# Order of work inside a VectorE pipeline slot of the fused attention and mixture-of-experts kernel: position of the score-maximum reductions

A Trainium2 kernel in raw Bass, reviewed for correctness before it was run.

## The reference

~~~python
import numpy as np
import jax
import jax.numpy as jnp
def _softmax(x, axis=-1):
    return jax.nn.softmax(x, axis=axis)
def _gelu(x):
    return jax.nn.gelu(x, approximate=True)
def _silu(x):
    return jax.nn.silu(x)
def _sigmoid(x):
    return jax.nn.sigmoid(x)
def _layernorm(x, axis=-1, eps=1e-05):
    m = jnp.mean(x, axis=axis, keepdims=True)
    v = jnp.var(x, axis=axis, keepdims=True)
    return (x - m) / jnp.sqrt(v + eps)
def _scatter_add(tgt, idx, src, axis=0):
    return tgt.at[idx].add(src)
def _segment_sum(src, seg, n):
    return jax.ops.segment_sum(src, seg, n)
kernel_name = 'mk_xattn_ffn_d1_seqx_r4_0c28ee'
def setup_inputs(seed: int=0):
    np.random.seed(seed)
    _w = jnp.asarray
    def _rec_inputs():
        import jax
        import jax.numpy as jnp
        _rk = jax.random.key(seed)
        x = -0.0002928 + 1 * jax.random.normal(jax.random.fold_in(_rk, 1), (8, 256, 256), jnp.float32)
        _lenS = 256 - jax.random.randint(jax.random.fold_in(_rk, 7), (8,), 0, max(1, 256 // 4) + 1, jnp.int32)
        _lenS2 = 256 - jax.random.randint(jax.random.fold_in(_rk, 8), (8,), 0, max(1, 256 // 4) + 1, jnp.int32)
        _ctx_1024P = jax.random.normal(jax.random.fold_in(_rk, 11), (8, 16, 256), jnp.float32)
        _ctx_1024c = jax.random.dirichlet(jax.random.fold_in(_rk, 511), 0.3 * jnp.ones((16,), jnp.float32), (8, 256))
        _ctx_1024t = jnp.einsum('bsk,bkd->bsd', _ctx_1024c, _ctx_1024P)
        _ctx_1024t = _ctx_1024t * jax.lax.rsqrt(jnp.mean(jnp.square(_ctx_1024t)) + 1e-12) * 0.953939
        ctx_1024 = -1.39393e-06 + 0.999914 * (_ctx_1024t + 0.3 * jax.random.normal(jax.random.fold_in(_rk, 611), (8, 256, 256), jnp.float32))
        return (x, ctx_1024)
    x, ctx_1024 = _rec_inputs()
    def _L0_xattn_setup():
        import jax, jax.numpy as jnp
        import numpy as np
        DIM = 256
        NUM_HEADS = 16
        HEAD_DIM = DIM // NUM_HEADS
        key = jax.random.key(seed)
        ks = jax.random.split(key, 11)
        B, N, C = (2, 512, DIM)
        s = 1.0 / np.sqrt(C)
        inp = {'q': jax.random.normal(ks[0], (B, N, C), jnp.float32), 'k': jax.random.normal(ks[1], (B, N, C), jnp.float32), 'v': jax.random.normal(ks[2], (B, N, C), jnp.float32), 'Wq': jax.random.normal(ks[3], (C, C), jnp.float32) * s, 'bq': jnp.zeros((C,), jnp.float32), 'Wk': jax.random.normal(ks[4], (C, C), jnp.float32) * s, 'bk': jnp.zeros((C,), jnp.float32), 'Wv': jax.random.normal(ks[5], (C, C), jnp.float32) * s, 'bv': jnp.zeros((C,), jnp.float32), 'Wo': jax.random.normal(ks[6], (C, C), jnp.float32) * s, 'bo': jnp.zeros((C,), jnp.float32)}
        return inp
    _L0_xattn_all = _L0_xattn_setup()
    _L0_xattn_in = {k: v for k, v in _L0_xattn_all.items() if k in ('Wq', 'bq', 'Wk', 'bk', 'Wv', 'bv', 'Wo', 'bo')}
    del _L0_xattn_all
    def _L0_ffn_setup():
        import jax, jax.numpy as jnp
        import numpy as np
        B, S, H, M, E, K = (4, 512, 256, 1024, 8, 2)
        key = jax.random.key(seed)
        ks = jax.random.split(key, 6)
        x = jax.random.normal(ks[0], (B, S, H), dtype=jnp.float32)
        Wr = jax.random.normal(ks[1], (E, H), dtype=jnp.float32) * (1.0 / np.sqrt(H))
        W1 = jax.random.normal(ks[2], (E, M, H), dtype=jnp.float32) * np.sqrt(2.0 / (H + M))
        b1 = jax.random.normal(ks[3], (E, M), dtype=jnp.float32) * 1e-06
        W2 = jax.random.normal(ks[4], (E, H, M), dtype=jnp.float32) * np.sqrt(2.0 / (H + M))
        b2 = jax.random.normal(ks[5], (E, H), dtype=jnp.float32) * 1e-06
        return {'x': x, 'Wr': Wr, 'W1': W1, 'b1': b1, 'W2': W2, 'b2': b2}
    _L0_ffn_all = _L0_ffn_setup()
    _L0_ffn_in = {k: v for k, v in _L0_ffn_all.items() if k in ('Wr', 'W1', 'b1', 'W2', 'b2')}
    del _L0_ffn_all
    return {'x': x, 'ctx_1024': ctx_1024, 'L0_xattn_Wq': _L0_xattn_in['Wq'], 'L0_xattn_bq': _L0_xattn_in['bq'], 'L0_xattn_Wk': _L0_xattn_in['Wk'], 'L0_xattn_bk': _L0_xattn_in['bk'], 'L0_xattn_Wv': _L0_xattn_in['Wv'], 'L0_xattn_bv': _L0_xattn_in['bv'], 'L0_xattn_Wo': _L0_xattn_in['Wo'], 'L0_xattn_bo': _L0_xattn_in['bo'], 'L0_ffn_Wr': _L0_ffn_in['Wr'], 'L0_ffn_W1': _L0_ffn_in['W1'], 'L0_ffn_b1': _L0_ffn_in['b1'], 'L0_ffn_W2': _L0_ffn_in['W2'], 'L0_ffn_b2': _L0_ffn_in['b2']}
def reference(x, ctx_1024, L0_xattn_Wq, L0_xattn_bq, L0_xattn_Wk, L0_xattn_bk, L0_xattn_Wv, L0_xattn_bv, L0_xattn_Wo, L0_xattn_bo, L0_ffn_Wr, L0_ffn_W1, L0_ffn_b1, L0_ffn_W2, L0_ffn_b2):
    import jax
    import jax.numpy as jnp
    def _L0_xattn_ref(q, k, v, Wq, bq, Wk, bk, Wv, bv, Wo, bo):
        import jax, jax.numpy as jnp
        import numpy as np
        DIM = 256
        NUM_HEADS = 16
        HEAD_DIM = DIM // NUM_HEADS
        B, Nq, C = q.shape
        Nkv = k.shape[1]
        H, D = (NUM_HEADS, HEAD_DIM)
        qh = (q @ Wq.T + bq).reshape(B, Nq, H, D).transpose(0, 2, 1, 3)
        kh = (k @ Wk.T + bk).reshape(B, Nkv, H, D).transpose(0, 2, 1, 3)
        vh = (v @ Wv.T + bv).reshape(B, Nkv, H, D).transpose(0, 2, 1, 3)
        scale = D ** (-0.5)
        attn = jax.nn.softmax(jnp.einsum('bhqd,bhkd->bhqk', qh, kh) * scale, axis=-1)
        out = jnp.einsum('bhqk,bhkd->bhqd', attn, vh)
        out = out.transpose(0, 2, 1, 3).reshape(B, Nq, C)
        return out @ Wo.T + bo
    def _L0_ffn_ref(x, Wr, W1, b1, W2, b2):
        import jax, jax.numpy as jnp
        import numpy as np
        B, S, H, M, E, K = (4, 512, 256, 1024, 8, 2)
        logits = jnp.einsum('bsh,eh->bse', x, Wr)
        probs = jax.nn.softmax(logits, axis=-1)
        top_v, top_i = jax.lax.top_k(probs, K)
        top_v = top_v / jnp.sum(top_v, axis=-1, keepdims=True)
        out = jnp.zeros_like(x)
        for e in range(E):
            w_e = jnp.sum(jnp.where(top_i == e, top_v, 0.0), axis=-1)
            h = jnp.einsum('bsh,mh->bsm', x, W1[e]) + b1[e]
            h = jax.nn.gelu(h, approximate=False)
            y = jnp.einsum('bsm,hm->bsh', h, W2[e]) + b2[e]
            out = out + y * w_e[..., None]
        return out
    x = x + _L0_xattn_ref(_layernorm(x, axis=-1), ctx_1024, ctx_1024, L0_xattn_Wq, L0_xattn_bq, L0_xattn_Wk, L0_xattn_bk, L0_xattn_Wv, L0_xattn_bv, L0_xattn_Wo, L0_xattn_bo)
    x = x + _L0_ffn_ref(_layernorm(x, axis=-1), L0_ffn_Wr, L0_ffn_W1, L0_ffn_b1, L0_ffn_W2, L0_ffn_b2)
    return x
_drawn_inputs = setup_inputs
def setup_inputs(seed=0):
    import zlib
    import numpy as np
    out = dict(_drawn_inputs(seed))
    spreads = {'L0_xattn_bq': (0.0, 0.1),
     'L0_xattn_bk': (0.0, 0.1),
     'L0_xattn_bv': (0.0, 0.1),
     'L0_xattn_bo': (0.0, 0.1)}
    factors = {}
    for name, (base, spread) in spreads.items():
        noise = np.random.default_rng([zlib.crc32(name.encode()), seed]).standard_normal(out[name].shape)
        drawn = base * np.exp(spread * noise) if base else spread * noise
        out[name] = jnp.asarray(drawn.astype(out[name].dtype))
    for name, factor in factors.items():
        out[name] = (out[name] * factor).astype(out[name].dtype)
    return out
~~~

## The kernel before

This version passed the check below.

Parts that the change does not touch are left out, as marked.

~~~python
import concourse.bass as bass
from concourse import mybir
from contextlib import ExitStack
B, N, C = 8, 256, 256
H = 16
D = C // H
E, M = 8, 1024
P = 128
KC = C // P
JT = N // P
MC = M // P
TOK = B * N
PAIRS = TOK * 2
NT = PAIRS // P + E - 1
REG = TOK + P
HR = 64
R3 = 3 * D
VW = D + 2
OW = D + 1
ROW = 272
R_ID, R_W = C, C + 1
EPS = 1e-5
XS, WS, HS = 1024.0, 512.0, 8.0
EW = 2 * 2 * KC * M
W2 = 2 * KC * M
CH = 1024
NCH = 2 * KC * M // CH
PRE = 6
LAG_ST, LAG_PV = 4, 6
SLOTS = H
W_SLOTS = (6, 8, 10, 12)
VR = 4
ON_DVE = (0, 5, 10)
LN2, ROUTE = 5, 11
STEPS = B + 4
def cross_attention_moe(nc, x, ctxT, wqT, wkT, wvT, woT, bqkv, bo, wrT, w12, b1, b2, out):
    fp32, fp16, bf16 = mybir.dt.float32, mybir.dt.float16, mybir.dt.bfloat16
    i32, u32 = mybir.dt.int32, mybir.dt.uint32
    ALU, ACT, X = mybir.AluOpType, mybir.ActivationFunctionType, mybir.AxisListType.X
    ds = bass.ds
    q_st = nc.dram_tensor("q_stacked", (B, H, HR, N), fp16, kind="Internal").ap()
    k_st = nc.dram_tensor("k_stacked", (B, H, HR, N), fp16, kind="Internal").ap()
    routed = nc.dram_tensor("routed_rows", (E * REG + P, ROW), fp32, kind="Internal").ap()
    acc = nc.dram_tensor("accumulated", (TOK + P, C), fp32, kind="Internal").ap()
    with ExitStack() as ctx:
        def sb(name, shape, dt=fp32):
            return ctx.enter_context(nc.sbuf_tensor(name, shape, dt))
        Wx = sb("expert_weights", [P, E, EW], fp16)
        spare = Wx[:, PRE:E, :].rearrange("p e w -> p (e w)")
        NQ = 3 * H * N
        NV = VR * JT * H * VW
        Qs = spare[:, 0:NQ].rearrange("p (r h n) -> p r h n", r=3, h=H)
        Vh = spare[:, NQ:NQ + NV].rearrange("p (r j h d) -> p r j h d", r=VR, j=JT, h=H)
        AREA = 10240
# ... lines 55 to 70 left out
        VAT = a.at
# ... lines 72 to 106 left out
        base = sb("next_row", [P, E])
        mx = sb("maxima", [P, 2 * JT * (H // 2)])
        mrow = sb("minus_max_rows", [2 * JT * (H // 2), P], fp16)
        minus_half = sb("minus_half", [P, JT])
# ... lines 111 to 142 left out
        half_bank = [ctx.enter_context(nc.psum_tensor(f"banks{i}", [P, 1024], fp32)) for i in range(2)]
        bank = [half_bank[i // 2][:, (i % 2) * 512:(i % 2 + 1) * 512] for i in range(4)]
        bank += [ctx.enter_context(nc.psum_tensor(f"bank{i}", [P, 512], fp32)) for i in range(4, 8)]
        up_b = [half_bank[g][:, :].rearrange("p (m s n) -> p m s n", s=2, n=P) for g in range(2)]
        S_b = [bank[i][:, :].rearrange("p (j n) -> p j n", j=JT) for i in (0, 1)]
        T_b = [bank[i][:, :].rearrange("p (j n) -> p j n", j=JT) for i in (2, 3)]
        O_b = [bank[i][:, 0:JT * 4 * OW].rearrange("p (j h d) -> p j h d", j=JT, h=4) for i in (4, 5)]
        J_b = [bank[6], bank[7]]
        def semaphore(name):
            return ctx.enter_context(nc.semaphore(name))
        s_acc_pad_out, s_b1_in, s_b2_in, s_base_set, s_bo_in, s_both_hot, s_bqkv_in = (
            semaphore(n) for n in ("acc_pad_out", "b1_in", "b2_in", "base_set", "bo_in", "both_hot", "bqkv_in"))
        s_const_set, s_consts, s_ctx_in, s_down_mm, s_exp_done, s_exp_gap, s_gap, s_gelu_done = (
            semaphore(n) for n in ("const_set", "consts", "ctx_in", "down_mm", "exp_done", "exp_gap", "gap", "gelu_done"))
        s_h_high, s_h_split, s_iotas, s_k_back, s_k_mm, s_k_out, s_k_high, s_k_split = (
            semaphore(n) for n in ("h_high", "h_split", "iotas", "k_back", "k_mm", "k_out", "k_high", "k_split"))
        s_ln1_steps, s_ln2_steps, s_logit_mm, s_logit_read, s_maxT_mm, s_maxT_read, s_max_done, s_max_row_in = (
            semaphore(n) for n in ("ln1_steps", "ln2_steps", "logit_mm", "logit_read", "maxT_mm", "maxT_read", "max_done", "max_row_in"))
        s_meta_in, s_oT_mm, s_oT_read, s_o_read, s_out, s_p_low, s_pad_made, s_pad_out = (
            semaphore(n) for n in ("meta_in", "oT_mm", "oT_read", "o_read", "out", "p_low", "pad_made", "pad_out"))
        s_pad_zero, s_pair_rows, s_pair_weight, s_pos_f, s_pv_mm, s_q_back, s_q_mm, s_q_out = (
            semaphore(n) for n in ("pad_zero", "pair_rows", "pair_weight", "pos_f", "pv_mm", "q_back", "q_mm", "q_out"))
        s_q_high, s_q_split, s_q_zero_out, s_q_zero, s_k_ones, s_v_ones, s_rows_zero, s_p_low_v, s_rank_mm, s_rank_read, s_route_steps = (
            semaphore(n) for n in ("q_high", "q_split", "q_zero_out", "q_zero", "k_ones", "v_ones", "rows_zero", "p_low_v", "rank_mm", "rank_read", "route_steps"))
        s_router_split, s_rowT_mm, s_rowT_read, s_row_parts, s_rows_in, s_rstd, s_rstd2, s_rstd2_base = (
            semaphore(n) for n in ("router_split", "rowT_mm", "rowT_read", "row_parts", "rows_in", "rstd", "rstd2", "rstd2_base"))
        s_rstd_base, s_s_mm, s_scattered, s_st_mm, s_summed, s_sums_inverted, s_table, s_table_const = (
            semaphore(n) for n in ("rstd_base", "s_mm", "scattered", "st_mm", "summed", "sums_inverted", "table", "table_const"))
        s_table_steps, s_tile_T_mm, s_tile_T_read, s_up_mm, s_v_high, s_v_mm, s_v_split = (
            semaphore(n) for n in ("table_steps", "tile_T_mm", "tile_T_read", "up_mm", "v_high", "v_mm", "v_split"))
        s_w_high, s_w_low, s_wk_in, s_wo_in, s_wq_in, s_wr_in, s_wv_in, s_x1_mm = (
            semaphore(n) for n in ("w_high", "w_low", "wk_in", "wo_in", "wq_in", "wr_in", "wv_in", "x1_mm"))
        s_x1_out, s_x1_read, s_xT_mm, s_xT_read, s_x_in, s_x_res_bias, s_x_res_in, s_xn_done = (
            semaphore(n) for n in ("x1_out", "x1_read", "xT_mm", "xT_read", "x_in", "x_res_bias", "x_res_in", "xn_done"))
        s_y_high, s_y_read, s_y_weighted, s_up_read, s_h_low = (
            semaphore(n) for n in ("y_high", "y_read", "y_weighted", "up_read", "h_low"))
        s_w_in = [semaphore(f"w_in{i}") for i in range(2)]
# ... lines 180 to 236 left out
        def _(sp):
# ... lines 238 to 266 left out
            def step(t, static):
                b_a, b_s, b_c, b_d, b_e = stages(t, static)
                e = expert_of(t, static)
                if b_a is not None and (not static or b_a > 0):
# ... lines 271 to 367 left out
        def _(pe):
            mm = nc.tensor.matmul
            def attend_scores(b, h):
# ... lines 371 to 373 left out
                if due(H * b + h - 1):
                    pe.wait_ge(s_max_done, H * b + h - 1)
                for j in range(JT):
                    last = mm(S_b[h % 2][:, j, :], Qs[:, ds(b % 3, 1), h, j * P:(j + 1) * P],
                              Ks[:, ds(b % 3, 1), h // 2, :], start=True, stop=True)
                last.then_inc(s_s_mm, 1)
            def attend_scores_T(b, h):
                if h == 0:
# ... lines 382 to 431 left out
            def step(t, static):
                b_a, b_s, b_c, b_d, b_e = stages(t, static)
                for i in range(SLOTS):
                    if b_a is not None:
# ... lines 436 to 439 left out
                    if b_c is not None and i == 0:
                        if before := bank_user_before("maxT", t, static):
                            pe.wait_ge(*before)
                        pe.wait_ge(s_max_done, H * (b_c + 1))
                        nc.tensor.transpose(J_b[bank_of("maxT")][0:32, 0:P], mx[:, :], id32[:, :]).then_inc(
                            s_maxT_mm, 1)
                    if b_a is not None and i == 2:
                        pe.wait_ge(s_wv_in, 16)
# ... lines 448 to 471 left out
                    if b_d is not None:
# ... lines 473 to 485 left out
                        if i == 15:
# ... lines 487 to 496 left out
                            last.then_inc(s_logit_mm, 1)
                    if b_s is not None:
                        attend_scores(b_s, i)
                    b, h = head_at(i, LAG_ST, b_c, b_d)
                    if b is not None:
# ... lines 502 to 582 left out
        def _(act):
            A = nc.scalar.activation
# ... lines 585 to 594 left out
            def step(t, static):
                b_a, b_s, b_c, b_d, b_e = stages(t, static)
                e = expert_of(t, static)
                for i in range(SLOTS):
# ... lines 599 to 623 left out
                    if b_c is not None and i == 0:
                        act.wait_ge(s_maxT_mm, b_c + 1)
                        if due(64 * b_c):
                            act.wait_ge(s_max_row_in, 64 * b_c)
# ... lines 628 to 640 left out
                    if b_d is not None:
                        if i == 7:
                            act.wait_ge(s_oT_mm, b_d + 1)
                            act.wait_ge(s_bqkv_in, 16)
                            if due(b_d):
                                act.wait_ge(s_x1_mm, b_d)
                            ps = J_b[bank_of("oT")][:, :].rearrange("p (k n) -> p k n", k=KC)
                            for k in range(KC):
                                last = A(oT[:, k, :], ps[:, k, :], ACT.Identity, bias=bqkv_s[:, 2 * KC + k:2 * KC + k + 1])
                            last.then_inc(s_oT_read, 1)
                        if i == 14:
                            act.wait_ge(s_rowT_mm, b_d + 1)
                            if due(b_d):
                                act.wait_ge(s_logit_mm, b_d)
                            ps = J_b[bank_of("rowT")][:, :].bitcast(fp16).rearrange("p (j s n) -> p j s n", j=JT, s=4)
                            A(xt2[:, :, :, :], ps, ACT.Copy).then_inc(s_rowT_read, 1)
                    b, h = head_at(i, LAG_ST, b_c, b_d)
                    if b is not None:
                        act.wait_ge(s_st_mm, H * b + h + 1)
                        if due(H * b + h - 3):
                            act.wait_ge(s_pv_mm, H * b + h - 3)
                        A(Pe[:, h % 4, :, :], T_b[h % 2], ACT.Exp, scale=float(D) ** -0.5).then_inc(s_exp_done, 1)
                    if e is not None and i in W_SLOTS:
                        if static and t == STEPS - 2 and i == W_SLOTS[0]:
                            act.wait_ge(s_pv_mm, H * B)
                        w_high(e, W_SLOTS.index(i))
            pipeline(act, step)
            for c in range(NCH):
                w_high(E - 1, c)
            def copy_T(t, p):
                act.wait_ge(s_tile_T_mm, t + 1)
                if due(2 * (t - 1)):
                    act.wait_ge(s_up_mm, 2 * (t - 1))
                ps = bank[6][:, 0:2 * P].bitcast(fp16).rearrange("p (s n) -> p s n", s=2 * KC)
                A(xT[:, p, :, :], ps, ACT.Copy).then_inc(s_tile_T_read, 1)
            def hidden_low(t, p):
                for g in range(2):
                    act.wait_ge(s_up_mm, 2 * t + g + 1)
                    if due(2 * (t - 2) + g + 1):
                        act.wait_ge(s_h_split, 2 * (t - 2) + g + 1)
                    A(h32[:, p, 4 * g:4 * g + 4, :], up_b[g][:, :, 1, :], ACT.Copy).then_inc(s_h_low, 1)
            def gelu(t, p):
                e = act.value_load(te_i[0:1, ds(t, 1)], min_val=0, max_val=E - 1)
                for m in range(MC):
                    if m % 4 == 0:
                        act.wait_ge(s_up_read, 2 * t + m // 4 + 1)
                    A(h32[:, p, m, :], h32[:, p, m, :], ACT.Gelu, bias=b1_s[:, ds(e * MC + m, 1)],
                      scale=1 / (XS * WS)).then_inc(s_gelu_done, 1)
            act.wait_ge(s_table, 3)
            act.wait_ge(s_b1_in, 16)
            copy_T(0, 0)
            hidden_low(0, 0)
            copy_T(1, 1)
            gelu(0, 0)
            hidden_low(1, 1)
            copy_T(2, 0)
            gelu(1, 1)
            hidden_low(2, 0)
            copy_T(3, 1)
            gelu(2, 0)
            with act.Fori(3, NT - 2, 2) as t:
                hidden_low(t, 1)
                copy_T(t + 1, 0)
                gelu(t, 1)
                hidden_low(t + 1, 0)
                copy_T(t + 2, 1)
                gelu(t + 1, 0)
            hidden_low(NT - 2, 1)
            copy_T(NT - 1, 0)
            gelu(NT - 2, 1)
            hidden_low(NT - 1, 0)
            gelu(NT - 1, 0)
        @block.vector
        def _(dve):
            V = nc.vector
            V.memset(pad[:, :], 0.0).then_inc(s_pad_zero, 1)
            dve.wait_ge(s_pad_zero, 1)
            dve.wait_ge(s_iotas, 4)
            V.tensor_scalar(pad[:, R_ID:R_ID + 1].bitcast(i32), tok[:, 0:1], TOK, None, ALU.add).then_inc(s_pad_made, 2)
            V.memset(Ks, 1.0).then_inc(s_k_ones, 1)
            V.memset(Vh[:, :, :, :, D:D + 1], 1.0).then_inc(s_v_ones, 1)
            V.memset(rows[:, :, R_W + E:ROW], 0.0).then_inc(s_rows_zero, 1)
            V.memset(one8[:, :], 1.0).then_inc(s_table_const, 1)
            def split_router():
                dve.wait_ge(s_wr_in, 16)
                V.tensor_scalar(wr[:, 0, :, :], wr32[:, :, :], WS, None, ALU.mult).then_inc(s_router_split, 1)
                dve.wait_ge(s_router_split, 1)
                V.scalar_tensor_tensor(out=wr[:, 1, :, :], in0=wr32[:, :, :], scalar=WS, in1=wr[:, 0, :, :],
                                       op0=ALU.mult, op1=ALU.subtract).then_inc(s_router_split, 1)
            def w_low(e, c):
                n = NCH * e + c
                dve.wait_ge(s_w_high, n + 1)
                hi, lo = halves(e, c)
                V.scalar_tensor_tensor(out=lo, in0=staged(c, hi), scalar=WS, in1=hi,
                                       op0=ALU.mult, op1=ALU.subtract).then_inc(s_w_low, 1)
            def low_T(name, dst, first, high, b):
                dve.wait_ge(high, b + 1)
                ps = J_b[bank_of(name)][:, :].rearrange("p (c n) -> p c n", c=KC)
                for c in range(KC):
                    last = V.scalar_tensor_tensor(out=dst[:, 1, c, :], in0=ps[:, c, :], scalar=bqkv_s[:, first + c:first + c + 1],
                                                  in1=dst[:, 0, c, :], op0=ALU.add, op1=ALU.subtract)
                return last
            def norm_stats(src, st, m, steps, before):
                for j in range(JT):
                    last = V.bn_stats(st[:, j, :], src[:, j, :])
                last.then_inc(steps, 1)
                dve.wait_ge(steps, apart(dve, before + 1))
                for j in range(JT):
                    last = V.bn_aggr(m[:, j, :], st[:, j, :])
                last.then_inc(steps, 1)
            def step(t, static):
                b_a, b_s, b_c, b_d, b_e = stages(t, static)
                e = expert_of(t, static)
                for i in range(SLOTS):
                    if b_e is not None:
                        if i == 0:
                            dve.wait_ge(s_logit_mm, b_e + 1)
                            V.tensor_scalar(lg[:, :, :], J_b[bank_of("logit")][:, 0:JT * E].rearrange(
                                "p (j e) -> p j e", j=JT), 1 / (XS * WS), None, ALU.mult).then_inc(s_logit_read, 1)
                            dve.wait_ge(s_logit_read, apart(dve, b_e + 1))
                            for j in range(JT):
                                last = V.max(top[:, j, :], lg[:, j, :])
                            last.then_inc(s_route_steps, 1)
                            dve.wait_ge(s_route_steps, apart(dve, ROUTE * b_e + 1))
                            for j in range(JT):
                                last = V.max_index(topi[:, j, :], top[:, j, :], lg[:, j, :])
                            last.then_inc(s_route_steps, 1)
                            if due(b_e):
                                dve.wait_ge(s_exp_gap, b_e)
                            V.tensor_tensor(gap[:, :], top[:, :, 1], top[:, :, 0], ALU.subtract).then_inc(s_gap, 1)
                            dve.wait_ge(s_route_steps, ROUTE * b_e + 2)
                            V.tensor_copy(topf[:, :, :], topi[:, :, 0:2]).then_inc(s_route_steps, 1)
                            dve.wait_ge(s_route_steps, ROUTE * b_e + 3)
                            V.tensor_tensor(
                                hot[:, :, :, :], expert_no[:, :].unsqueeze(1).unsqueeze(1).broadcast_to([P, JT, 2, E]),
                                topf[:, :, :].unsqueeze(3).broadcast_to([P, JT, 2, E]), ALU.is_equal).then_inc(s_route_steps, 1)
                            dve.wait_ge(s_route_steps, ROUTE * b_e + 4)
                            if due(b_e):
                                dve.wait_ge(s_rank_mm, b_e)
                            V.tensor_tensor(both[:, :, :], hot[:, :, 0, :], hot[:, :, 1, :], ALU.add).then_inc(
                                s_both_hot, 1)
                        if i == 2:
                            dve.wait_ge(s_exp_gap, b_e + 1)
                            V.tensor_scalar(den[:, :], eg[:, :], 1.0, None, ALU.add).then_inc(s_route_steps, 1)
                            dve.wait_ge(s_route_steps, ROUTE * b_e + 5)
                            V.reciprocal(wt[:, :, 0], den[:, :]).then_inc(s_route_steps, 1)
                            dve.wait_ge(s_route_steps, ROUTE * b_e + 6)
                            V.tensor_tensor(wt[:, :, 1], wt[:, :, 0], eg[:, :], ALU.mult).then_inc(s_pair_weight, 1)
                            dve.wait_ge(s_pair_weight, b_e + 1)
                            V.tensor_tensor(hw[:, :, :, :], hot[:, :, :, :],
                                                      wt[:, :, :].unsqueeze(3).broadcast_to([P, JT, 2, E]), ALU.mult).then_inc(s_route_steps, 1)
                            dve.wait_ge(s_route_steps, ROUTE * b_e + 7)
                            V.tensor_tensor(rows[:, :, R_W:R_W + E], hw[:, :, 0, :], hw[:, :, 1, :], ALU.add).then_inc(s_route_steps, 1)
                            V.tensor_copy(rows[:, :, R_ID].bitcast(i32), tok[:, ds(b_e * JT, JT)]).then_inc(s_route_steps, 1)
                        if i == 4:
                            dve.wait_ge(s_rank_mm, b_e + 1)
                            if due(b_e):
                                dve.wait_ge(s_rank_read, b_e)
                            ps = J_b[bank_of("rank")]
                            V.tensor_tensor(pos8[:, :, :], ps[:, 0:JT * E].rearrange("p (j e) -> p j e", j=JT),
                                                      base[:, :].unsqueeze(1).broadcast_to([P, JT, E]), ALU.add).then_inc(s_route_steps, 1)
                            dve.wait_ge(s_route_steps, ROUTE * b_e + 10)
                            V.tensor_tensor(base[:, :], ps[:, JT * E:(JT + 1) * E], base[:, :], ALU.add).then_inc(
                                s_rank_read, 1)
                            V.tensor_tensor(hp[:, :, :, :], hot[:, :, :, :],
                                                      pos8[:, :, :].unsqueeze(2).broadcast_to([P, JT, 2, E]), ALU.mult).then_inc(s_route_steps, 1)
                            dve.wait_ge(s_route_steps, ROUTE * b_e + 11)
                            V.tensor_reduce(posf[:, :], hp[:, :, :, :].rearrange("p j k e -> p (j k) e"), X,
                                            ALU.add).then_inc(s_pos_f, 1)
                            dve.wait_ge(s_pos_f, b_e + 1)
                            if due(64 * b_e):
                                dve.wait_ge(s_scattered, 64 * b_e)
                            V.tensor_copy(pos[:, :], posf[:, :]).then_inc(s_pair_rows, 1)
                    if b_a is not None:
                        if i == 0:
                            dve.wait_ge(s_x_in, 16 * (b_a + 1))
                            if due(2 * b_a):
                                dve.wait_ge(s_xn_done, 2 * b_a)
                            norm_stats(x_in, stats, mv, s_ln1_steps, 2 * b_a)
                        if i == 1:
                            low_T("k", k16, KC, s_k_high, b_a).then_inc(s_k_split, 1)
                        if i == 2:
                            dve.wait_ge(s_rstd, b_a + 1)
                            if due(b_a):
                                dve.wait_ge(s_xT_mm, b_a)
                            for j in range(JT):
                                V.tensor_scalar(xn[:, j, :], x_in[:, j, :], mv[:, j, 0:1], rstd[:, j:j + 1],
                                                ALU.subtract, ALU.mult).then_inc(s_xn_done, 1)
                        if i == 3:
                            dve.wait_ge(s_v_high, b_a + 1)
                            r = ds(b_a % VR, 1)
                            V.tensor_tensor(Vl[:, r, :, :, :].rearrange("p r j h d -> p (r j) h d"),
                                            J_b[bank_of("v")][:, :].rearrange("p (j h d) -> p j h d", j=JT, h=H),
                                            Vh[:, r, :, :, 0:D].rearrange("p r j h d -> p (r j) h d"),
                                            ALU.subtract).then_inc(s_v_split, 1)
                        if i == 7:
                            low_T("q", q16, 0, s_q_high, b_a).then_inc(s_q_split, 1)
                    if b_d is not None:
                        if i == 9:
                            dve.wait_ge(s_x1_mm, b_d + 1)
                            dve.wait_ge(s_x_res_bias, b_d + 1)
                            if due(16 * b_d):
                                dve.wait_ge(s_x1_out, 16 * b_d)
                            if due(LN2 * b_d):
                                dve.wait_ge(s_ln2_steps, LN2 * b_d)
                            V.tensor_tensor(x1[:, :, :], J_b[bank_of("x1")][:, :].rearrange("p (j c) -> p j c", j=JT),
                                            x_res[:, :, :], ALU.add).then_inc(s_x1_read, 1)
                            dve.wait_ge(s_x1_read, b_d + 1)
                            norm_stats(x1, stats2, mv2, s_ln2_steps, LN2 * b_d)
                        if i == 11:
                            dve.wait_ge(s_rstd2, b_d + 1)
                            if due(b_d):
                                dve.wait_ge(s_row_parts, b_d)
                            for j in range(JT):
                                V.tensor_scalar(xn2[:, j, :], x1[:, j, :], mv2[:, j, 0:1], rstd2[:, j:j + 1],
                                                ALU.subtract, ALU.mult).then_inc(s_ln2_steps, 1)
                            dve.wait_ge(s_ln2_steps, LN2 * b_d + 4)
                            if due(64 * b_d):
                                dve.wait_ge(s_scattered, 64 * b_d)
                            dve.wait_ge(s_rows_zero, 1)
                            V.tensor_scalar(rows16[:, :, 0:C], xn2[:, :, :], XS, None, ALU.mult).then_inc(
                                s_ln2_steps, 1)
                            dve.wait_ge(s_ln2_steps, LN2 * b_d + 5)
                            V.scalar_tensor_tensor(out=rows16[:, :, C:2 * C], in0=xn2[:, :, :], scalar=XS,
                                                   in1=rows16[:, :, 0:C], op0=ALU.mult, op1=ALU.subtract).then_inc(
                                s_row_parts, 1)
                    if e is not None and i - 1 in W_SLOTS:
                        w_low(e, W_SLOTS.index(i - 1))
                    if b_s is not None:
                        dve.wait_ge(s_s_mm, H * b_s + i + 1)
                        if i == 0:
                            if due(b_s):
                                dve.wait_ge(s_maxT_mm, b_s)
                        V.tensor_reduce(mx[:, :].rearrange("p (s j h) -> p s j h", s=2, j=JT)[:, i % 2, :, i // 2],
                                        S_b[i % 2], X, ALU.max).then_inc(s_max_done, 1)
                    b, h = head_at(i, LAG_ST, b_c, b_d)
                    if b is not None and h in ON_DVE:
                        dve.wait_ge(s_exp_done, H * b + h + 1)
                        p_low(V, h).then_inc(s_p_low_v, 1)
                    b, h = head_at(i, LAG_PV, b_c, b_d)
                    if b is not None and h % 4 == 3:
                        g = h // 4
                        dve.wait_ge(s_pv_mm, H * b + 4 * g + 4)
                        if due(4 * b + g):
                            dve.wait_ge(s_o_read, 4 * b + g)
                        V.reciprocal(rsum[:, :, :], O_b[g % 2][:, :, :, D]).then_inc(s_sums_inverted, 1)
                        dve.wait_ge(s_sums_inverted, 4 * b + g + 1)
                        if g == 0:
                            if due(b):
                                dve.wait_ge(s_oT_mm, b)
                        V.tensor_tensor(o_n[:, :, g * 4 * D:(g + 1) * 4 * D].rearrange("p j (h d) -> p j h d", h=4),
                                        O_b[g % 2][:, :, :, 0:D],
                                        rsum[:, :, :].unsqueeze(3).broadcast_to([P, JT, 4, D]), ALU.mult).then_inc(
                            s_o_read, 1)
                    if static and t == 0 and i == 6:
                        split_router()
            dve.wait_ge(s_iotas, 4)
            V.tensor_copy(base[:, :], region[:, :]).then_inc(s_base_set, 1)
            dve.wait_ge(s_base_set, 1)
            pipeline(dve, step)
            dve.wait_ge(s_rank_read, B)
            dve.wait_ge(s_table_const, 1)
            V.tensor_copy(pad_at[:, :], base[0:1, :]).then_inc(s_table, 1)
            V.scalar_tensor_tensor(out=tni[:, 0, :], in0=base[0:1, :], scalar=float(P - 1), in1=region[0:1, :],
                                        op0=ALU.add, op1=ALU.subtract).then_inc(s_table_steps, 1)
            dve.wait_ge(s_table_steps, 1)
            V.tensor_scalar(tni[:, 1, :], tni[:, 0, :], 7, None, ALU.arith_shift_right).then_inc(s_table_steps, 1)
            dve.wait_ge(s_table_steps, 2)
            V.tensor_copy(tn[:, :], tni[:, 1, :]).then_inc(s_table_steps, 1)
            dve.wait_ge(s_table_steps, 3)
            V.tensor_tensor_scan(tcum[:, :], one8[:, :], tn[:, :], 0.0, ALU.mult, ALU.add).then_inc(s_table_steps, 1)
            dve.wait_ge(s_table_steps, 4)
            V.tensor_tensor(tle[:, :, :], tcum[:, :].unsqueeze(1).broadcast_to([1, NT, E]),
                                 tix[:, :].unsqueeze(2).broadcast_to([1, NT, E]), ALU.is_le).then_inc(s_table_steps, 1)
            dve.wait_ge(s_table_steps, 5)
            V.tensor_reduce(tex[:, :], tle[:, :, :], X, ALU.add).then_inc(s_table_steps, 1)
            dve.wait_ge(s_table_steps, 6)
            V.tensor_tensor(tlx[:, :, :], tle[:, :, :], tn[:, :].unsqueeze(1).broadcast_to([1, NT, E]), ALU.mult).then_inc(s_table_steps, 1)
            dve.wait_ge(s_table_steps, 7)
            V.tensor_reduce(tskip[:, :], tlx[:, :, :], X, ALU.add).then_inc(s_table_steps, 1)
            dve.wait_ge(s_table_steps, 8)
            V.tensor_tensor(trow[:, :], tix[:, :], tskip[:, :], ALU.subtract).then_inc(s_table_steps, 1)
            dve.wait_ge(s_table_steps, 9)
            V.tensor_scalar(trow[:, :], trow[:, :], float(P), None, ALU.mult).then_inc(s_table_steps, 1)
            dve.wait_ge(s_table_steps, 10)
            V.scalar_tensor_tensor(out=trow[:, :], in0=tex[:, :], scalar=float(REG), in1=trow[:, :],
                                        op0=ALU.mult, op1=ALU.add).then_inc(s_table_steps, 1)
            dve.wait_ge(s_table_steps, 11)
            V.tensor_scalar(tr_i[:, :], trow[:, :], float(E * REG), None, ALU.min).then_inc(s_table, 1)
            V.tensor_scalar(te_i[:, :], tex[:, :], float(E - 1), None, ALU.min).then_inc(s_table, 1)
            dve.wait_ge(s_table, 3)
            for c in range(NCH):
                w_low(E - 1, c)
            def sum_hidden(t, p):
                for g in range(2):
                    dve.wait_ge(s_h_low, 2 * t + g + 1)
                    h = h32[:, p, 4 * g:4 * g + 4, :]
                    V.tensor_tensor(h, up_b[g][:, :, 0, :], h, ALU.add).then_inc(s_up_read, 1)
            def split_hidden(t, p):
                for g in range(2):
                    m = slice(4 * g, 4 * g + 4)
                    dve.wait_ge(s_gelu_done, MC * t + 4 * g + 4)
                    if g == 0:
                        if due(t - 1):
                            dve.wait_ge(s_down_mm, t - 1)
                    V.tensor_scalar(hh[:, p, m, :], h32[:, p, m, :], HS, None, ALU.mult).then_inc(s_h_high, 1)
                    dve.wait_ge(s_h_high, 2 * t + g + 1)
                    V.scalar_tensor_tensor(out=hl[:, p, m, :], in0=h32[:, p, m, :], scalar=HS, in1=hh[:, p, m, :],
                                           op0=ALU.mult, op1=ALU.subtract).then_inc(s_h_split, 1)
            def weigh(t, p):
                e = dve.value_load(te_i[0:1, ds(t, 1)], min_val=0, max_val=E - 1)
                dve.wait_ge(s_down_mm, t + 1)
                if due(t):
                    dve.wait_ge(s_y_weighted, t)
                V.scalar_tensor_tensor(out=y[:, 2, :], in0=bank[4 + p][:, 0:C], scalar=1 / (HS * WS),
                                       in1=b2_bc[:, ds(e, 1), :].rearrange("p e c -> p (e c)"),
                                       op0=ALU.mult, op1=ALU.add).then_inc(s_y_high, 1)
                dve.wait_ge(s_y_high, t + 1)
                V.scalar_tensor_tensor(out=y[:, 2, :], in0=bank[4 + p][:, C:2 * C], scalar=1 / (HS * WS), in1=y[:, 2, :],
                                       op0=ALU.mult, op1=ALU.add).then_inc(s_y_read, 1)
                dve.wait_ge(s_y_read, t + 1)
                dve.wait_ge(s_meta_in, 16 * (t + 1))
                if due(16 * (t - 1)):
                    dve.wait_ge(s_summed, 16 * (t - 1))
                V.tensor_scalar(y[:, p, :], y[:, 2, :], meta[:, p, ds(e + 1, 1)], None, ALU.mult).then_inc(
                    s_y_weighted, 1)
            dve.wait_ge(s_b2_in, 16)
            sum_hidden(0, 0)
            split_hidden(0, 0)
            sum_hidden(1, 1)
            weigh(0, 0)
            split_hidden(1, 1)
            sum_hidden(2, 0)
            weigh(1, 1)
            split_hidden(2, 0)
            with dve.Fori(3, NT - 2, 2) as t:
                sum_hidden(t, 1)
                weigh(t - 1, 0)
                split_hidden(t, 1)
                sum_hidden(t + 1, 0)
                weigh(t, 1)
                split_hidden(t + 1, 0)
            sum_hidden(NT - 2, 1)
            weigh(NT - 3, 0)
            split_hidden(NT - 2, 1)
            sum_hidden(NT - 1, 0)
            weigh(NT - 2, 1)
            split_hidden(NT - 1, 0)
            weigh(NT - 1, 0)
        @block.gpsimd
        def _(pool):
            G = nc.gpsimd
# ... lines 993 to 1015 left out
            def step(t, static):
                b_a, b_s, b_c, b_d, b_e = stages(t, static)
                for i in range(SLOTS):
                    if b_a is not None and i == 0:
# ... lines 1020 to 1061 left out
_ARGS = ["x", "ctxT", "wqT", "wkT", "wvT", "woT", "bqkv", "bo", "wrT", "w12", "b1", "b2"]
def kernel(x, ctx_1024, L0_xattn_Wq, L0_xattn_bq, L0_xattn_Wk, L0_xattn_bk, L0_xattn_Wv, L0_xattn_bv, L0_xattn_Wo,
# ... lines 1064 to 1088 left out
    args = [nc.dram_tensor(f"in_{n}", arrays[n].shape, mybir.dt.from_np(arrays[n].dtype), kind="ExternalInput").ap()
            for n in _ARGS]
    res = nc.dram_tensor("out_x", (B, N, C), mybir.dt.float32, kind="ExternalOutput").ap()
# ... lines 1092 to 1095 left out
~~~

## The change

The attention phase is a software pipeline of 16 slots per step. In each slot TensorE computes one head's scores into one of two PSUM banks, and VectorE reduces them to row maxima in `mx`. TensorE needs that reduction before it can reuse the score bank, so the change makes it the first VectorE work of every slot, ahead of routing, layer norm, residual splits and weight splitting. Waits, operands and increments keep their form; only the place within the slot changes.

~~~diff
--- before.py
+++ after.py
@@ -751,8 +751,15 @@
             def step(t, static):
                 b_a, b_s, b_c, b_d, b_e = stages(t, static)
                 e = expert_of(t, static)
                 for i in range(SLOTS):
+                    if b_s is not None:
+                        dve.wait_ge(s_s_mm, H * b_s + i + 1)
+                        if i == 0:
+                            if due(b_s):
+                                dve.wait_ge(s_maxT_mm, b_s)
+                        V.tensor_reduce(mx[:, :].rearrange("p (s j h) -> p s j h", s=2, j=JT)[:, i % 2, :, i // 2],
+                                        S_b[i % 2], X, ALU.max).then_inc(s_max_done, 1)
                     if b_e is not None:
                         if i == 0:
                             dve.wait_ge(s_logit_mm, b_e + 1)
                             V.tensor_scalar(lg[:, :, :], J_b[bank_of("logit")][:, 0:JT * E].rearrange(
@@ -865,15 +872,8 @@
                                                    in1=rows16[:, :, 0:C], op0=ALU.mult, op1=ALU.subtract).then_inc(
                                 s_row_parts, 1)
                     if e is not None and i - 1 in W_SLOTS:
                         w_low(e, W_SLOTS.index(i - 1))
-                    if b_s is not None:
-                        dve.wait_ge(s_s_mm, H * b_s + i + 1)
-                        if i == 0:
-                            if due(b_s):
-                                dve.wait_ge(s_maxT_mm, b_s)
-                        V.tensor_reduce(mx[:, :].rearrange("p (s j h) -> p s j h", s=2, j=JT)[:, i % 2, :, i // 2],
-                                        S_b[i % 2], X, ALU.max).then_inc(s_max_done, 1)
                     b, h = head_at(i, LAG_ST, b_c, b_d)
                     if b is not None and h in ON_DVE:
                         dve.wait_ge(s_exp_done, H * b + h + 1)
                         p_low(V, h).then_inc(s_p_low_v, 1)
~~~

## The check

The check is the build for the chip, then a run in the instruction-level simulator with its race detector on. The run must end, and the outputs must be finite and agree with the reference within bounds. The ways it can end:

A. it passes
B. a data race: two accesses to the same memory (SBUF, PSUM or DRAM) that nothing orders, a PSUM bank conflict among them
C. a semaphore race: a wait that different increments can meet, or an increment or clear that is not ordered with a wait and can change what the wait sees
D. deadlock or hang: instructions wait on each other for ever, whether the build finds the cycle, the simulator stops, or the run times out
E. NaN or inf turns up in an output or on the way
F. wrong values: finite, but they differ from the reference by more than the check allows
G. a read of memory that was never written or still holds another tile's data, or an access out of bounds
H. the build refuses the kernel: no space, an operand or instruction that the hardware rules do not allow, or a check of the builder such as low-precision accumulation
I. the chip stops the program with an error

## The review, before the run

The instruction and its semaphores are unchanged, so the question is what VectorE now postpones while it waits for `s_s_mm`.

**Stages.** `STEPS = B + 4` and the `head_at` use imply b_a=t, b_s=t-1, b_c=t-2, b_d=t-3, b_e=t-4. All five are live from t=4 to t=7.

**Counts.** `s_max_done` and `s_s_mm` still advance by 16 per batch, one per slot, in the same order. Safe.

**Score banks.** `attend_scores` waits for `s_max_done >= H*b+h-1`, which is the reduction two heads earlier on the same bank. The reduction waits for `H*b_s+i+1`. Safe from races and PSUM collisions.

**`mx`.** The overwrite at i==0 still follows `dve.wait_ge(s_maxT_mm, b_s)`. The transpose waits for `s_max_done >= H*(b_c+1)`, complete by slot 15 of the previous step. No race.

**Probability path.** `p_low` runs at lag 4 and PV at lag 6, so PV depends on an earlier VectorE slot. The `O_b` normalisation stays at the end of the slot. Safe.

**New blocking edge.** VectorE slot i now does nothing until TensorE has issued the scores of slot i. TensorE issues them after its projections, `maxT`, and the b_d work of that slot. None of that earlier work may therefore need a result from the same VectorE slot.

- k: read by VectorE in slot 1; the `v` matmul that can reuse a bank comes in slot 2. Plausibly safe.
- v, q, x1: their VectorE reads are at 3, 7 and 9, and those of v and q appear to trail their producers by one slot. Later bank users probably wait on an earlier VectorE slot, though some TensorE lines are hidden.
- rank: its VectorE read is in slot 4 and needs `both_hot` from slot 0. This is safe if the rank matmul is in slots 1 to 4 and the next user of its bank comes in a later slot.
- logit: TensorE writes it in slot 15, and VectorE reads it in slot 0 of the **next** step, as b_e work. This is the least trustworthy place.

**Slot 0 with numbers.** Only two shared banks exist, `J_b = [bank[6], bank[7]]`. `logit` is the last job of a step, so one bank still holds unread logits when slot 0 begins.

TensorE has a `b_a` block just before `maxT`. With VectorE's k read in slot 1, that block is almost certainly the k projection at i==0. The k result is not released until VectorE slot 1, so k and `maxT` cannot share a bank; even the old order would have hung. One of them must take the logit bank. The visible guard is `if before := bank_user_before("maxT", t, static): pe.wait_ge(*before)`. Alternating ten users k, maxT, v, rank, xT, q, oT, x1, rowT, logit gives `maxT` the logit bank.

At t=4:
- TensorE waits for `s_logit_read >= 1` before `maxT`, or before k, which comes earlier still. `attend_scores(3, 0)` lies behind that wait.
- VectorE, at the top of slot 0, waits for `s_s_mm >= 16*3+1 = 49`. The count is 48 after three batches. It then also needs `s_maxT_mm >= 3`, where the count is 2.
- The only increment of `s_logit_read` is VectorE's `tensor_scalar` into `lg`, now below that wait.

This is a closed cycle of two in-order engines. In the old order `lg` was read first, needing only `s_logit_mm >= 1` from the previous step, which released TensorE. Steps 0 to 3 do not show the cycle because b_e is absent.

**Remaining doubt.** `bank_of`, `bank_user_before` and the k slot are hidden. If k ran in slot 1 and took the logit bank, with `maxT` on the rowT bank, the change would be safe.

**Others.** Arithmetic, shapes and dtypes are unchanged, so wrong values, NaN or a build refusal for operands are unlikely.

A 10%, B 2%, C 2%, D 84%, E 0.5%, F 0.5%, G 0.5%, H 0.5%, I 0%.

Forecast: D

## The result

The version deadlocked.

~~~text
DeadlockException: Deadlock detected!
simulate(): machine quiescent with 5 timeline(s) still parked — deadlock:
  core 0 I-7325: parked on SemWait { wait: SyncWait { sync_type: semaphore, id: 167, ant_name: Some("s_mm"), wait_mode: sem_ge_reg, wait_value: None, wait_reg: Some("DVE_tmp_7322") }, receive_overhead_ns: 11 }
  core 0 I-8473: parked on SemWait { wait: SyncWait { sync_type: semaphore, id: 123, ant_name: Some("ln1_steps"), wait_mode: sem_ge_reg, wait_value: None, wait_reg: Some("Pool_tmp_8468") }, receive_overhead_ns: 8 }
  core 0 I-8787: parked on SemWait { wait: SyncWait { sync_type: semaphore, id: 122, ant_name: Some("k_split"), wait_mode: sem_ge_reg, wait_value: None, wait_reg: Some("SP_tmp_258") }, receive_overhead_ns: 0 }
  core 0 I-8840: parked on SemWait { wait: SyncWait { sync_type: semaphore, id: 126, ant_name: Some("logit_read"), wait_mode: sem_ge_reg, wait_value: None, wait_reg: Some("PE_tmp_1490") }, receive_overhead_ns: 12 }
  core 0 I-9269: parked on SemWait { wait: SyncWait { sync_type: semaphore, id: 127, ant_name: Some("maxT_mm"), wait_mode: sem_ge_reg, wait_value: None, wait_reg: Some("Activation_tmp_6080") }, receive_overhead_ns: 4 }
  Core 0: PE waits for DVE, DVE waits for PE.
  The program has branches, so an instruction said to be still to come may never run.
  Core 0: PE is stuck at I-8840 (FusedRegOps, just before kernel.py:444): logit_read (Sem126) is 0 and must be >= 1. DVE I-7330 (TensorScalarPtr, kernel.py:765) would add 1, but comes 3 instructions after I-7325, where DVE is stuck; 4 more instructions would add to it.
  Core 0: DVE is stuck at I-7325 (EventSemaphore, just before kernel.py:760): s_mm (Sem167) is 48 and must be >= 49. PE I-1534 (Matmult, kernel.py:377) would add 1, but comes 9 instructions after I-8840, where PE is stuck; 31 more instructions would add to it.
  Core 0: ACT is stuck at I-9269 (FusedRegOps, just before kernel.py:628): maxT_mm (Sem127) is 2 and must be >= 3. PE I-1503 (Matmult, kernel.py:444) would add 1, but comes 1 instruction after I-8840, where PE is stuck; 2 more instructions would add to it.
  Core 0: PL is stuck at I-8473 (EventSemaphore, just before kernel.py:1013): ln1_steps (Sem123) is 8 and must be >= 10. DVE I-7369 (BNStats, kernel.py:745) would add 1, but comes 22 instructions after I-7325, where DVE is stuck; 1 more instruction would add to it.
  Core 0: SP is stuck at I-8787 (FusedRegOps, just before kernel.py:289): k_split (Sem122) is 4 and must be >= 5. DVE I-7382 (TensorScalarPtr, kernel.py:740) would add 1, but comes 30 instructions after I-7325, where DVE is stuck.
~~~

## The repair

A later version passed the same check. Against the failing version:

~~~diff
--- before.py
+++ after.py
@@ -742,29 +742,31 @@
                 return last
             def norm_stats(src, st, m, steps, before):
                 for j in range(JT):
                     last = V.bn_stats(st[:, j, :], src[:, j, :])
                 last.then_inc(steps, 1)
                 dve.wait_ge(steps, apart(dve, before + 1))
                 for j in range(JT):
                     last = V.bn_aggr(m[:, j, :], st[:, j, :])
                 last.then_inc(steps, 1)
+            def head_maxima(b, i):
+                dve.wait_ge(s_s_mm, H * b + i + 1)
+                if i == 0:
+                    if due(b):
+                        dve.wait_ge(s_maxT_mm, b)
+                V.tensor_reduce(mx[:, :].rearrange("p (s j h) -> p s j h", s=2, j=JT)[:, i % 2, :, i // 2],
+                                S_b[i % 2], X, ALU.max).then_inc(s_max_done, 1)
             def step(t, static):
                 b_a, b_s, b_c, b_d, b_e = stages(t, static)
                 e = expert_of(t, static)
                 for i in range(SLOTS):
-                    if b_s is not None:
-                        dve.wait_ge(s_s_mm, H * b_s + i + 1)
-                        if i == 0:
-                            if due(b_s):
-                                dve.wait_ge(s_maxT_mm, b_s)
-                        V.tensor_reduce(mx[:, :].rearrange("p (s j h) -> p s j h", s=2, j=JT)[:, i % 2, :, i // 2],
-                                        S_b[i % 2], X, ALU.max).then_inc(s_max_done, 1)
+                    if b_s is not None and i > 0:
+                        head_maxima(b_s, i)
                     if b_e is not None:
                         if i == 0:
                             dve.wait_ge(s_logit_mm, b_e + 1)
                             V.tensor_scalar(lg[:, :, :], J_b[bank_of("logit")][:, 0:JT * E].rearrange(
                                 "p (j e) -> p j e", j=JT), 1 / (XS * WS), None, ALU.mult).then_inc(s_logit_read, 1)
                             dve.wait_ge(s_logit_read, apart(dve, b_e + 1))
                             for j in range(JT):
                                 last = V.max(top[:, j, :], lg[:, j, :])
                             last.then_inc(s_route_steps, 1)
@@ -867,18 +869,20 @@
                             dve.wait_ge(s_rows_zero, 1)
                             V.tensor_scalar(rows16[:, :, 0:C], xn2[:, :, :], XS, None, ALU.mult).then_inc(
                                 s_ln2_steps, 1)
                             dve.wait_ge(s_ln2_steps, LN2 * b_d + 5)
                             V.scalar_tensor_tensor(out=rows16[:, :, C:2 * C], in0=xn2[:, :, :], scalar=XS,
                                                    in1=rows16[:, :, 0:C], op0=ALU.mult, op1=ALU.subtract).then_inc(
                                 s_row_parts, 1)
                     if e is not None and i - 1 in W_SLOTS:
                         w_low(e, W_SLOTS.index(i - 1))
+                    if b_s is not None and i == 0:
+                        head_maxima(b_s, i)
                     b, h = head_at(i, LAG_ST, b_c, b_d)
                     if b is not None and h in ON_DVE:
                         dve.wait_ge(s_exp_done, H * b + h + 1)
                         p_low(V, h).then_inc(s_p_low_v, 1)
                     b, h = head_at(i, LAG_PV, b_c, b_d)
                     if b is not None and h % 4 == 3:
                         g = h // 4
                         dve.wait_ge(s_pv_mm, H * b + 4 * g + 4)
                         if due(4 * b + g):
~~~

## Which parts matter

Each of these was run through the same check:

- only the part of the repair at lines 751 to 751 (from `def step(t, static):`) of the failing version: deadlocked, as before
- the repair without its part at lines 755 to 761 (from `if b_s is not None:`) of the failing version: failed with a data race ("PsumBankConflict: PSUM bank conflict (core 0): PE WRITE(banks0) and the earlier DVE READ(banks0) both use PSUM bank 0, partitions 0-31, and nothing orders them: the earlier instruction is DVE instruction #35 and engine PE is only synchronized with DVE instructions through #34. Two engines may not access one 2048-byte PSUM bank within the same 32-partition quadrant at the same time, reads included and whether or not their bytes overlap (here partitions 0-127 on DVE and 0-127 on PE): the bank is one single-ported RAM per partition and the hardware does not")
- the repair without its part at lines 876 to 876 (from `b, h = head_at(i, LAG_ST, b_c, b_d)`) of the failing version: deadlocked, as before

## Why

The fault is the place of one wait in VectorE's in-order stream. After the change, slot 0 of a step begins with `dve.wait_ge(s_s_mm, H * b_s + i + 1)`. Below it in the same slot stands the `tensor_scalar` into `lg`, whose `.then_inc(s_logit_read, 1)` tells TensorE that the logits have left their PSUM bank.

The counts fix the trip. `s_mm` must be 49 = 16*3+0+1, so `b_s` is 3 and `i` is 0. `logit_read` must be 1, so the logits are those of batch 0. `maxT_mm` must be 3, so `b_c` is 2. `k_split` must be 5, so `b_a` is 4. Every one of these belongs to step t=4, and all but `k_split`, which VectorE raises in slot 1, to its slot 0.

**Code order on TensorE, slot 0.**
1. `if before := bank_user_before("maxT", t, static): pe.wait_ge(*before)`. The tool shows this wait to be on `logit_read`, so `maxT` takes the bank that still holds the logits.
2. The `maxT` transpose, at kernel.py:444.
3. `attend_scores(b_s, i)`, whose last matmul raises `s_mm` to 49.

**Code order on VectorE, slot 0, failing version.**
1. The wait for `s_mm` >= 49. The count is 48 after three batches.
2. `dve.wait_ge(s_maxT_mm, b_s)`, which needs 3 where the count is 2.
3. The reduction at kernel.py:760.
4. The read of the logits at kernel.py:765, which alone makes `logit_read` 1.

TensorE is held at its item 1 and needs VectorE's item 4. VectorE is held at its item 1 and needs TensorE's item 3. Neither can move. Steps 0 to 3 pass because the first logits are written in slot 15 of step 3.

The other three parked engines only follow. ScalarE waits for the third `maxT` transpose. GpSimd waits for `ln1_steps`, which VectorE raises later in slot 0. SP waits for `k_split`, which VectorE raises in slot 1.

**The repair.** For `i == 0` the reduction returns to its old place, below the routing, layer-norm and weight-splitting work. VectorE then reads the logits first, TensorE passes its bank wait, transposes, and issues the scores that the reduction wants. For `i > 0` the reduction stays at the top of the slot, and that version passed. So the cycle lay in slot 0 alone. This is a cure: the cycle is gone, and no wait or count was weakened.

**What the partial runs show.**
- The helper `head_maxima` alone is never called, and the kernel deadlocked as before. It only avoids writing the block twice.
- With the late slot-0 call but the early block kept for every slot, head 0 is reduced twice and `s_max_done` runs one ahead. TensorE's wait for `H * b + h - 1` then no longer proves that the reduction two heads earlier has finished reading its bank, and the check reported a PSUM bank conflict. Which reduction is "DVE instruction #35" is not settled. The run stopped there, so it says nothing about the original cycle, whose early wait was still present.
- With `i > 0` at the top and no late call, head 0 is never reduced. Counting gives 15 increments of `s_max_done` for batch 0, where the `maxT` block asks for 16. At t=2 TensorE would stop there, while VectorE in slot 1 waits for `s_mm` >= 18 with 16 present. The run did deadlock, but its message is not printed, so this second cycle is counted, not shown.

The change at the top and the late call are therefore needed together. How far down slot 0 the late call must stand is not settled. Any place below the logit read should break this cycle (not run).

## On a chip

The chip would hang too, because two in-order engines would each wait on a semaphore that only the other can raise. The Trainium skill's page on debugging hangs lists an unsatisfiable set of semaphore waits as a usual cause of kernel-level hangs, and the run would end at the execution timeout. This rests on that page and on the code order; no chip run is shown.

## The review in hindsight

The forecast was right, and so was the mechanism. The deciding step was to ask what VectorE now postpones while it waits for `s_s_mm`, and then to follow a result that crosses a step boundary: logits written in slot 15 and read in slot 0 of the next step.

The numbers held: 49 against 48, `s_logit_read` at least 1, `s_maxT_mm` 3 against 2, at t=4. The bank order was inferred from the rule that k and `maxT` could not share a bank even in the old order, and from alternating the ten users over the two banks. The tool confirmed the result, since TensorE is stuck just before the `maxT` transpose on `logit_read`. That also closes the remaining doubt the review left open: `maxT` does wait for the logit bank, although the slot of k itself is still not shown.

No real flaw shows. The review called k, read in slot 1, "Plausibly safe" and hedged on v, rank, q and x1, without being able to see all the TensorE lines. The passing repair, which keeps the early position in slots 1 to 15, shows that none of them hangs there.

## What to carry to other kernels

When a wait moves up in an in-order engine's stream, list every semaphore increment it now stands in front of, and ask whether the engine being waited for needs one of them, directly or through another engine, before it can satisfy the wait. In a software pipeline, do this for the first slot of a step with every stage live: a result written in the last slot of one step and released in the first slot of the next is easy to cut off, and the early steps run clean. When a counted reduction is moved for only some slots, see that each item is still done exactly once; a second one here gave a bank conflict, and a missing one a deadlock.
